# A change to a kernel

A Trainium2 kernel in Tile for eight cores. Each change is traced through the code before it is run; then its result is given, and at the end why.

## The reference

~~~python
import numpy as np
import jax
import jax.numpy as jnp
def _softmax(x, axis=-1):
    return jax.nn.softmax(x, axis=axis)
def _gelu(x):
    return jax.nn.gelu(x, approximate=True)
def _silu(x):
    return jax.nn.silu(x)
def _sigmoid(x):
    return jax.nn.sigmoid(x)
def _layernorm(x, axis=-1, eps=1e-05):
    m = jnp.mean(x, axis=axis, keepdims=True)
    v = jnp.var(x, axis=axis, keepdims=True)
    return (x - m) / jnp.sqrt(v + eps)
def _scatter_add(tgt, idx, src, axis=0):
    return tgt.at[idx].add(src)
def _segment_sum(src, seg, n):
    return jax.ops.segment_sum(src, seg, n)
kernel_name = 'mk_xattn_ffn_d1_seqx_r4_336b1c'
def setup_float32(seed: int=0):
    np.random.seed(seed)
    _w = jnp.asarray
    def _rec_inputs():
        import jax
        import jax.numpy as jnp
        _rk = jax.random.key(0)
        x = -0.0002928 + 1 * jax.random.normal(jax.random.fold_in(_rk, 1), (8, 256, 256), jnp.float32)
        _lenS = 256 - jax.random.randint(jax.random.fold_in(_rk, 7), (8,), 0, max(1, 256 // 4) + 1, jnp.int32)
        _lenS2 = 256 - jax.random.randint(jax.random.fold_in(_rk, 8), (8,), 0, max(1, 256 // 4) + 1, jnp.int32)
        _ctx_1024P = jax.random.normal(jax.random.fold_in(_rk, 11), (8, 16, 256), jnp.float32)
        _ctx_1024c = jax.random.dirichlet(jax.random.fold_in(_rk, 511), 0.3 * jnp.ones((16,), jnp.float32), (8, 256))
        _ctx_1024t = jnp.einsum('bsk,bkd->bsd', _ctx_1024c, _ctx_1024P)
        _ctx_1024t = _ctx_1024t * jax.lax.rsqrt(jnp.mean(jnp.square(_ctx_1024t)) + 1e-12) * 0.953939
        ctx_1024 = -1.39393e-06 + 0.999914 * (_ctx_1024t + 0.3 * jax.random.normal(jax.random.fold_in(_rk, 611), (8, 256, 256), jnp.float32))
        return (x, ctx_1024)
    x, ctx_1024 = _rec_inputs()
    def _L0_xattn_setup():
        import jax, jax.numpy as jnp
        import numpy as np
        E_PHI = 256
        E_F = 256
        HID = 256
        N_HEADS = 16
        HEAD_DIM = HID // N_HEADS
        key = jax.random.key(0)
        ks = jax.random.split(key, 9)
        B, S = (2, 512)
        s = 0.02
        return {'q': jax.random.normal(ks[0], (B, S, E_PHI), jnp.float32), 'k': jax.random.normal(ks[1], (B, S, E_PHI), jnp.float32), 'v': jax.random.normal(ks[2], (B, S, E_F), jnp.float32), 'W_q': jax.random.normal(ks[3], (E_PHI, HID), jnp.float32) * s, 'W_k': jax.random.normal(ks[4], (E_PHI, HID), jnp.float32) * s, 'W_v': jax.random.normal(ks[5], (E_F, HID), jnp.float32) * s, 'b_v': jax.random.normal(ks[6], (HID,), jnp.float32) * s, 'W_o': jax.random.normal(ks[7], (HID, E_F), jnp.float32) * s, 'b_o': jax.random.normal(ks[8], (E_F,), jnp.float32) * s}
    _L0_xattn_all = _L0_xattn_setup()
    _L0_xattn_in = {k: v for k, v in _L0_xattn_all.items() if k in ('W_q', 'W_k', 'W_v', 'b_v', 'W_o', 'b_o')}
    del _L0_xattn_all
    def _L0_ffn_setup():
        import jax, jax.numpy as jnp
        import numpy as np
        E = 8
        K = 2
        CAP_FACTOR = 1.0
        key = jax.random.key(0)
        k0, k1, k2, k3 = jax.random.split(key, 4)
        B, S, M, H = (4, 512, 256, 1024)
        x = jax.random.normal(k0, (B, S, M), jnp.float32)
        wg = jax.random.normal(k1, (M, E), jnp.float32) * 0.02
        w1 = jax.random.normal(k2, (E, M, H), jnp.float32) * 0.02
        b1 = jnp.zeros((E, H), jnp.float32)
        w2 = jax.random.normal(k3, (E, H, M), jnp.float32) * 0.02
        b2 = jnp.zeros((E, M), jnp.float32)
        return {'x': x, 'wg': wg, 'w1': w1, 'b1': b1, 'w2': w2, 'b2': b2}
    _L0_ffn_all = _L0_ffn_setup()
    _L0_ffn_in = {k: v for k, v in _L0_ffn_all.items() if k in ('wg', 'w1', 'b1', 'w2', 'b2')}
    del _L0_ffn_all
    return {'x': x, 'ctx_1024': ctx_1024, 'L0_xattn_W_q': _L0_xattn_in['W_q'], 'L0_xattn_W_k': _L0_xattn_in['W_k'], 'L0_xattn_W_v': _L0_xattn_in['W_v'], 'L0_xattn_b_v': _L0_xattn_in['b_v'], 'L0_xattn_W_o': _L0_xattn_in['W_o'], 'L0_xattn_b_o': _L0_xattn_in['b_o'], 'L0_ffn_wg': _L0_ffn_in['wg'], 'L0_ffn_w1': _L0_ffn_in['w1'], 'L0_ffn_b1': _L0_ffn_in['b1'], 'L0_ffn_w2': _L0_ffn_in['w2'], 'L0_ffn_b2': _L0_ffn_in['b2']}
def reference_float32(x, ctx_1024, L0_xattn_W_q, L0_xattn_W_k, L0_xattn_W_v, L0_xattn_b_v, L0_xattn_W_o, L0_xattn_b_o, L0_ffn_wg, L0_ffn_w1, L0_ffn_b1, L0_ffn_w2, L0_ffn_b2):
    import jax
    import jax.numpy as jnp
    def _L0_xattn_ref(q, k, v, W_q, W_k, W_v, b_v, W_o, b_o):
        import jax, jax.numpy as jnp
        import numpy as np
        E_PHI = 256
        E_F = 256
        HID = 256
        N_HEADS = 16
        HEAD_DIM = HID // N_HEADS
        B, S, _ = q.shape
        qh = (q @ W_q).reshape(B, S, N_HEADS, HEAD_DIM)
        kh = (k @ W_k).reshape(B, S, N_HEADS, HEAD_DIM)
        vh = (v @ W_v + b_v).reshape(B, S, N_HEADS, HEAD_DIM)
        scale = 1.0 / jnp.sqrt(jnp.float32(HEAD_DIM))
        scores = jnp.einsum('bihd,bjhd->bhij', qh, kh) * scale
        i = jnp.arange(S)[:, None]
        j = jnp.arange(S)[None, :]
        keep = (j < i) | (i == 0) & (j == 0)
        scores = jnp.where(keep, scores, jnp.float32(-jnp.inf))
        probs = jax.nn.softmax(scores, axis=-1)
        attn = jnp.einsum('bhij,bjhd->bihd', probs, vh).reshape(B, S, HID)
        return attn @ W_o + b_o
    def _L0_ffn_ref(x, wg, w1, b1, w2, b2):
        import jax, jax.numpy as jnp
        import numpy as np
        E = 8
        K = 2
        CAP_FACTOR = 1.0
        B, S, M = x.shape
        N = B * S
        capacity = int(CAP_FACTOR * K * N // E)
        xt = x.reshape(N, M)
        logits = xt @ wg
        scores = jax.nn.softmax(logits, axis=-1)
        topv, topi = jax.lax.top_k(scores, K)
        topv = topv / jnp.sum(topv, axis=-1, keepdims=True)
        masks = jax.nn.one_hot(topi.T, E, dtype=jnp.int32)
        flat = masks.reshape(K * N, E)
        locs = jnp.cumsum(flat, axis=0) - 1
        pos = jnp.sum(locs * flat, axis=-1).reshape(K, N).T
        valid = pos < capacity
        gate = topv * valid.astype(topv.dtype)
        pos_c = jnp.where(valid, pos, 0)
        xk = xt[:, None, :] * valid[..., None].astype(xt.dtype)
        disp = jnp.zeros((E, capacity, M), xt.dtype)
        disp = disp.at[topi, pos_c].add(xk)
        h = jax.nn.relu(jnp.einsum('ecm,emh->ech', disp, w1) + b1[:, None, :])
        y = jnp.einsum('ech,ehm->ecm', h, w2) + b2[:, None, :]
        out = jnp.sum(gate[..., None] * y[topi, pos_c], axis=1)
        return out.reshape(B, S, M)
    x = x + _L0_xattn_ref(_layernorm(x, axis=-1), ctx_1024, ctx_1024, L0_xattn_W_q, L0_xattn_W_k, L0_xattn_W_v, L0_xattn_b_v, L0_xattn_W_o, L0_xattn_b_o)
    x = x + _L0_ffn_ref(_layernorm(x, axis=-1), L0_ffn_wg, L0_ffn_w1, L0_ffn_b1, L0_ffn_w2, L0_ffn_b2)
    return x
_drawn_inputs = setup_float32
def setup_float32(seed=0):
    import zlib
    import numpy as np
    out = dict(_drawn_inputs(seed))
    spreads = {'L0_ffn_b1': (0.0, 0.1), 'L0_ffn_b2': (0.0, 0.1)}
    factors = {'L0_xattn_W_q': 7.937, 'L0_xattn_W_k': 7.055, 'L0_xattn_b_v': 4.772}
    for name, (base, spread) in spreads.items():
        noise = np.random.default_rng([zlib.crc32(name.encode()), seed]).standard_normal(out[name].shape)
        drawn = base * np.exp(spread * noise) if base else spread * noise
        out[name] = jnp.asarray(drawn.astype(out[name].dtype))
    for name, factor in factors.items():
        out[name] = (out[name] * factor).astype(out[name].dtype)
    return out
def setup_inputs():
    return {k: jnp.asarray(v).astype(jnp.bfloat16) for k, v in setup_float32(0).items()}
def reference(**inputs):
    out = reference_float32(**{k: v.astype(jnp.float32) for k, v in inputs.items()})
    return jax.tree.map(lambda v: v.astype(jnp.bfloat16), out)
~~~

## The kernel

This version passes the check below.

~~~python
import contextlib
import numpy as np
import ml_dtypes
import concourse.bass as bass
from concourse import mybir
from concourse.libnrt import PhysicalAddress, get_dma_mask_from_physical, logical_to_physical_core_id
BF = mybir.dt.bfloat16
F32 = mybir.dt.float32
I32 = mybir.dt.int32
U32 = mybir.dt.uint32
ET = mybir.EngineType
ALU = mybir.AluOpType
ACT = mybir.ActivationFunctionType
AX = mybir.AxisListType
R8 = ("core_a", "core_b", "hbm")
NEG = -1.0e30
C_ID, C_ON, C_KR, A_END = 0, 128, 256, 258
C_N0, C_N1, C_T0, C_T1, M_END = 0, 128, 256, 384, 512
C_US, C_IO, C_E8, C_END = 0, 128, 640, 648
def input_shard_spec():
    return {"x": (R8, None, None), "ctx_1024": (R8, None, None)}
def _tables():
    p = np.arange(128)[:, None]
    f = np.arange(128)[None, :]
    a = np.zeros((128, A_END), np.float32)
    a[:, C_ID:C_ID + 128] = p == f
    a[:, C_KR] = -(p[:, 0] % 32 == 16).astype(np.float32)
    a[:, C_ON:C_ON + 128] = 1.0
    m = np.zeros((128, M_END), np.float32)
    c = np.zeros((128, C_END), np.float32)
    strict = np.where(f < p, 0.0, NEG)
    first = strict.copy()
    first[0, 0] = 0.0
    m[:, C_N0:C_N0 + 128] = first
    m[:, C_N1:C_N1 + 128] = strict
    m[:, C_T0:C_T0 + 128] = first.T
    m[:, C_T1:C_T1 + 128] = strict.T
    c[:, C_US:C_US + 128] = p < f
    c[:, C_IO:C_IO + 512] = np.arange(512)[None, :] - 256.0
    c[:, C_E8:C_E8 + 8] = np.arange(8)[None, :]
    rank = np.zeros((8, 128, 8), np.float32)
    for r in range(8):
        rank[r, :, :r] = 1.0
    bf = ml_dtypes.bfloat16
    return a.astype(bf), m.astype(bf), c.astype(bf), rank
def kernel(tc, ins, outs):
    nc = tc.nc
    out = outs[0]
    V, S, G, T = nc.vector, nc.scalar, nc.gpsimd, nc.tensor
    atab, mtab, ctab, rtab = _tables()
    atab = nc.inline_tensor(atab, "atab")
    mtab = nc.inline_tensor(mtab, "mtab")
    ctab = nc.inline_tensor(ctab, "ctab")
    rtab = nc.inline_tensor(rtab, "rtab")
    with contextlib.ExitStack() as es:
        cp = es.enter_context(tc.tile_pool(name="consts", bufs=1))
        wp = es.enter_context(tc.tile_pool(name="weights", bufs=1))
        ap = es.enter_context(tc.tile_pool(name="acts", bufs=1))
        tp = es.enter_context(tc.tile_pool(name="tmp", bufs=2))
        ps = es.enter_context(tc.tile_pool(name="ps", bufs=1, space=bass.MemoryType.PSUM))
        def big(name, shape=(128, 512), dt=F32):
            return ps.tile(list(shape), dt, tag="w", bufs=4, name=name)
        def ex(name, shape=(128, 512), dt=F32):
            return ps.tile(list(shape), dt, tag="e", bufs=2, name=name)
        def one(name, shape=(128, 512), dt=F32):
            return ps.tile(list(shape), dt, tag="q", bufs=2, name=name)
        S.preload_act_table_set("natural_log_exp_and_others")
        x_sb = ap.tile([128, 2, 256], BF, name="x_sb")
        c_sb = ap.tile([128, 2, 256], BF, name="c_sb")
        cta = cp.tile([128, A_END], BF, name="cta")
        mt = cp.tile([128, M_END], BF, name="mt")
        ct = cp.tile([128, C_END], BF, name="ct")
        wraw = {n: wp.tile([128, 2, 256], BF, name="w" + n) for n in "qkvo"}
        ld = lambda n: ins["L0_xattn_W_" + n][:, :].rearrange("(k p) f -> p k f", p=128)
        rt = cp.tile([128, 8], F32, name="rt")
        brow = cp.tile([1, 256], BF, name="brow")
        bvb = cp.tile([128, 256], BF, name="bvb")
        wg = wp.tile([128, 2, 8], BF, name="wg")
        b1p = cp.tile([128, 128], BF, name="b1p")
        boT = cp.tile([128, 2], BF, name="boT")
        b2sb = cp.tile([8, 256], BF, name="b2sb")
        nc.sync.dma_start(out=x_sb[:], in_=ins["x"][0].rearrange("(a p) d -> p a d", p=128))
        nc.scalar.dma_start(out=c_sb[:], in_=ins["ctx_1024"][0].rearrange("(a p) d -> p a d", p=128))
        nc.sync.dma_start(out=cta[:], in_=atab[:, :])
        nc.sync.dma_start(out=wraw["q"][:], in_=ld("q"))
        nc.sync.dma_start(out=wraw["k"][:], in_=ld("k"))
        nc.sync.dma_start(out=mt[:], in_=mtab[:, :])
        nc.sync.dma_start(out=wg[:], in_=ins["L0_ffn_wg"][:, :].rearrange("(k p) e -> p k e", p=128))
        nc.sync.dma_start(out=wraw["v"][:], in_=ld("v"))
        nc.sync.dma_start(out=wraw["o"][:], in_=ld("o"))
        nc.sync.dma_start(out=bvb[:], in_=ins["L0_xattn_b_v"][:].unsqueeze(0).to_broadcast([128, 256]))
        nc.sync.dma_start(out=brow[:], in_=ins["L0_xattn_b_o"][:].unsqueeze(0))
        nc.sync.dma_start(out=boT[:], in_=ins["L0_xattn_b_o"][:].rearrange("(k p) -> p k", p=128))
        nc.sync.dma_start(out=ct[:], in_=ctab[:, :])
        nc.sync.dma_start(out=b2sb[:], in_=ins["L0_ffn_b2"][:, :])
        nc.sync.dma_start(out=b1p[0:64, :], in_=ins["L0_ffn_b1"][:, :].rearrange("e (t p) -> (e t) p", p=128))
        w1, w2 = [], []
        for e in range(8):
            a = wp.tile([128, 2, 1024], BF, name=f"w1_{e}")
            b = wp.tile([128, 8, 256], BF, name=f"w2_{e}")
            nc.sync.dma_start(out=a[:], in_=ins["L0_ffn_w1"][e].rearrange("(k p) h -> p k h", p=128))
            nc.sync.dma_start(out=b[:], in_=ins["L0_ffn_w2"][e].rearrange("(k p) h -> p k h", p=128))
            if e == 1:
                pid = nc.sync.partition_id()
                nc.sync.dma_start(out=rt[:], in_=rtab[bass.ds(pid, 1), :, :].rearrange("o p r -> (o p) r"))
            w1.append(a)
            w2.append(b)
        ident = cta[:, C_ID:C_ID + 128]
        ones = cta[:, C_ON:C_ON + 128]
        ustrict = ct[:, C_US:C_US + 128]
        zz = cp.tile([128, 512], BF, name="zz")
        wqp = wp.tile([128, 2, 16, 32], BF, name="wqp")
        wkp = wp.tile([128, 2, 16, 32], BF, name="wkp")
        krow = cp.tile([128, 1], F32, name="krow")
        eps = cp.tile([128, 1], F32, name="eps")
        mpad = ap.tile([128, 2, 16, 32], BF, name="mpad")
        va = ap.tile([128, 2, 16, 17], BF, name="va")
        xn = ap.tile([128, 2, 256], BF, name="xn")
        cT = ap.tile([128, 2, 256], BF, name="cT")
        xT = ap.tile([128, 2, 256], BF, name="xT")
        kb = ap.tile([128, 4, 256], BF, name="kb")
        qb = ap.tile([128, 4, 256], BF, name="qb")
        qb2 = ap.tile([128, 4, 256], BF, name="qb2")
        pT = ap.tile([128, 3, 16, 128], BF, name="pT")
        mtmp = ap.tile([128, 2, 2, 2, 4], F32, name="mtmp")
        crow = cp.tile([1, 16], F32, name="crow")
        vtmp = ap.tile([128, 2, 256], F32, name="vtmp")
        xrT = ap.tile([128, 2, 256], BF, name="xrT")
        woT = wp.tile([128, 2, 256], BF, name="woT")
        wgo = wp.tile([128, 2, 2, 8], BF, name="wgo")
        wgc = wp.tile([128, 2, 8], F32, name="wgc")
        wgh = wp.tile([128, 2, 2, 8], BF, name="wgh")
        acc = ap.tile([128, 2, 256], F32, name="acc")
        x2 = ap.tile([128, 2, 256], BF, name="x2")
        at = ap.tile([128, 2, 256], BF, name="at")
        aT = ap.tile([128, 2, 256], BF, name="aT")
        rden = ap.tile([128, 2, 16], F32, name="rden")
        mx = ap.tile([128, 2, 8], F32, name="mx")
        idx = ap.tile([128, 2, 8], U32, name="idx")
        rs2 = ap.tile([128, 2], F32, name="rs2")
        nmr = ap.tile([128, 2], F32, name="nmr")
        nm = ap.tile([128, 2], F32, name="nm")
        V.memset(zz[:], 0.0)
        V.memset(wqp[:], 0.0)
        V.memset(eps[:], 1e-5)
        G.memset(wkp[:], 0.0)
        G.memset(mpad[:], 0.0)
        G.memset(va[:, :, :, 16:17], 1.0)
        G.memset(b1p[64:128, :], 0.0)
        G.memset(crow[:, 0:8], 1.0)
        G.memset(crow[:, 8:16], 0.0)
        vcopy = lambda o, i: V.tensor_copy(out=o, in_=i)
        scopy = lambda o, i: S.copy(out=o, in_=i)
        def mask4(c):
            return mt[:, c:c + 128].unsqueeze(1).to_broadcast([128, 4, 128])
        def transp_t(w, src, t):
            for k in range(2):
                T.transpose(w[:, k, :], src[:, t, k * 128:(k + 1) * 128], ident)
        sched = tc.manual_schedule(engines={ET.PE, ET.DVE, ET.Activation})
        sched.__enter__()
        warm = big("warm")
        creg = {}
        for eng, et in ((T, ET.PE), (S, ET.Activation), (V, ET.DVE)):
            for v in (1, 2, 256):
                r = nc.alloc_register(et, f"c{v}_{et.name}")
                eng.reg_mov(r, v)
                creg[et, v] = r
        def dummy(n, cols=512):
            for i in range(n):
                T.matmul(warm[:, 0:cols], lhsT=zz[:, 0:128], rhs=zz[:, 0:cols], start=True, stop=True)
        dummy(5)
        mv1 = tp.tile([128, 2, 2], F32, name="mv1")
        for t in range(2):
            st = tp.tile([128, 6], F32, name=f"st1{t}", tag="st")
            V.bn_stats(out=st[:], in_=x_sb[:, t, :])
            V.bn_aggr(out=mv1[:, t, :], in_=st[:])
        rs1 = tp.tile([128, 2], F32, name="rs1")
        S.activation(out=rs1[:], in_=mv1[:, :, 1], func=ACT.Ln, bias=eps[:])
        S.activation(out=rs1[:], in_=rs1[:], func=ACT.Exp, scale=-0.5)
        cps_ = [ex(f"tpc{t}", (128, 2, 128), BF) for t in range(2)]
        for t in range(2):
            transp_t(cps_[t], c_sb, t)
        dummy(2)
        vcopy(cT[:, :, 0:128], cps_[0][:])
        scopy(cT[:, :, 128:256], cps_[1][:])
        V.tensor_copy(out=krow[:], in_=cta[:, C_KR:C_KR + 1])
        for t in range(2):
            V.tensor_scalar(out=xn[:, t, :], in0=x_sb[:, t, :], scalar1=mv1[:, t, 0:1], scalar2=rs1[:, t:t + 1], op0=ALU.subtract, op1=ALU.mult)
        V.tensor_scalar(out=wqp[:, :, :, 0:16], in0=wraw["q"][:].rearrange("p k (h c) -> p k h c", c=16), scalar1=0.25, scalar2=None, op0=ALU.mult)
        V.tensor_copy(out=wkp[:, :, :, 0:16], in_=wraw["k"][:].rearrange("p k (h c) -> p k h c", c=16))
        xps_ = [ex(f"tpx{t}", (128, 2, 128), BF) for t in range(2)]
        for t in range(2):
            transp_t(xps_[t], xn, t)
            (scopy if t else vcopy)(xT[:, :, t * 128:(t + 1) * 128], xps_[t][:])
        qps = [one(f"qps{i}", (128, 2, 256)) for i in range(2)]
        kps = [big(f"kps{i}") for i in range(2)]
        for q in range(4):
            for k in range(2):
                T.matmul(kps[q // 2][:, (q % 2) * 256:(q % 2 + 1) * 256], lhsT=wkp[:, k, 4 * q:4 * q + 4, :].rearrange("p h c -> p (h c)"), rhs=cT[:, k, :], start=(k == 0), stop=(k == 1))
        for q in range(4):
            for k in range(2):
                T.matmul(qps[q // 2][:, q % 2, :], lhsT=wqp[:, k, 4 * q:4 * q + 4, :].rearrange("p h c -> p (h c)"), rhs=xT[:, k, :], start=(k == 0 and q % 2 == 0), stop=(k == 1), skip_group_check=True)
        for hf in range(2):
            S.activation(out=kb[:, 2 * hf:2 * hf + 2, :].rearrange("p q t -> p (q t)"), in_=kps[hf][:], func=ACT.Identity, bias=krow[:])
        V.tensor_copy(out=qb[:, 0:2, :], in_=qps[0][:])
        S.copy(out=qb[:, 2:4, :], in_=qps[1][:])
        def vproj():
            vps = ex("vps", (128, 2, 256))
            for t in range(2):
                for k in range(2):
                    T.matmul(vps[:, t], lhsT=cT[:, k, t * 128:(t + 1) * 128], rhs=wraw["v"][:, k, :], start=(k == 0), stop=(k == 1))
            scopy(vtmp[:], vps[:])
            G.tensor_tensor(out=va[:, :, :, 0:16], in0=vtmp[:].rearrange("p t (h c) -> p t h c", c=16), in1=bvb[:].rearrange("p (h c) -> p h c", c=16).unsqueeze(1).to_broadcast([128, 2, 16, 16]), op=ALU.add)
        def pair(tiles, lhs, rhs, jp, mask):
            for q in range(4):
                for j2 in range(2):
                    P = slice(64 * jp + 32 * j2, 64 * jp + 32 * j2 + 32)
                    T.matmul(tiles[j2][:, q * 128:(q + 1) * 128], lhsT=lhs(P, q), rhs=rhs(P, q), start=(q == 0 or mask is None), stop=(mask is None), skip_group_check=True)
            if mask is not None:
                for j2 in range(2):
                    T.matmul(tiles[j2][:], lhsT=ident, rhs=mask4(mask), start=False, stop=True, skip_group_check=True)
            return [w[:].rearrange("p (q i) -> p q i", q=4) for w in tiles]
        def sunit(nm, t, jt, jp, mask):
            return pair([big(f"{nm}{jp}{j2}") for j2 in range(2)], lambda P, q: qb[P, q, t * 128:(t + 1) * 128], lambda P, q: kb[P, q, jt * 128:(jt + 1) * 128], jp, mask)
        def tunit(blk, kt, t, jp, mask, al):
            us = pair([al(f"t{blk}{jp}{j2}") for j2 in range(2)], lambda P, q: kb[P, q, kt * 128:(kt + 1) * 128], lambda P, q: qb2[P, q, t * 128:(t + 1) * 128], jp, mask)
            for j2 in range(2):
                S.activation(out=pT[:, blk].rearrange("p (q j) i -> p j q i", j=4)[:, 2 * jp + j2], in_=us[j2], func=ACT.Exp)
        mx4 = mpad[:].rearrange("p t (q j) c -> p t j q c", j=4)
        def addmax(t, jp, eng):
            P = slice(64 * jp, 64 * jp + 64)
            for q in range(4):
                T.matmul(qps[q // 2][P, q % 2, t * 128:(t + 1) * 128], lhsT=mpad[:, t, 4 * q + 2 * jp:4 * q + 2 * jp + 2, :].rearrange("p h c -> p (h c)"), rhs=ident, start=False, stop=True, skip_group_check=True)
            for i in range(2):
                eng(qb2[P, 2 * i:2 * i + 2, t * 128:(t + 1) * 128], qps[i][P, :, t * 128:(t + 1) * 128])
        def rmax(dst, u):
            V.tensor_reduce(out=dst, in_=u, axis=AX.X, op=ALU.max)
        def s0(jp):
            return sunit("s0_", 0, 0, jp, C_N0)
        def s1(jt, jp):
            return sunit(f"s1{jt}_", 1, jt, jp, C_N1 if jt else None)
        def max0(jp, us):
            for j2 in range(2):
                rmax(mx4[:, 0, 2 * jp + j2, :, 16], us[j2])
        def max1(jt, jp, us):
            for j2 in range(2):
                rmax(mtmp[:, jp, jt, j2], us[j2])
        def both1(jp):
            V.tensor_tensor(out=mx4[:, 1, 2 * jp:2 * jp + 2, :, 16], in0=mtmp[:, jp, 0], in1=mtmp[:, jp, 1], op=ALU.max)
        def t0(jp, al):
            tunit(0, 0, 0, jp, C_T0, al)
        def t1(jp, al):
            tunit(1, 0, 1, jp, None, al)
        def t2(jp, al):
            tunit(2, 1, 1, jp, C_T1, al)
        def small_setup():
            wsum = big("wsum", (128, 8))
            for k in range(2):
                T.matmul(wsum[:], lhsT=ones, rhs=wg[:, k, :], start=(k == 0), stop=(k == 1))
            V.scalar_tensor_tensor(out=wgc[:], in0=wsum[:].unsqueeze(1).to_broadcast([128, 2, 8]), scalar=-1.0 / 256, in1=wg[:], op0=ALU.mult, op1=ALU.add)
            V.tensor_copy(out=wgh[:, 0], in_=wgc[:])
            V.tensor_tensor(out=wgh[:, 1], in0=wgc[:], in1=wgh[:, 0], op=ALU.subtract)
        def xr_setup():
            xrp = ex("xrp", (128, 2, 256), BF)
            for t in range(2):
                for k in range(2):
                    T.transpose(xrp[:, k, t * 128:(t + 1) * 128], x_sb[:, t, k * 128:(k + 1) * 128], ident)
            scopy(xrT[:], xrp[:])
        def wo_setup():
            wop = ex("wop", (128, 2, 256), BF)
            for t in range(2):
                for k in range(2):
                    T.transpose(wop[:, k, t * 128:(t + 1) * 128], wraw["o"][:, t, k * 128:(k + 1) * 128], ident)
            scopy(woT[:], wop[:])
        small_setup()
        u = s1(0, 0)
        max1(0, 0, u)
        u = s0(0)
        max0(0, u)
        xr_setup()
        vproj()
        u = s0(1)
        max0(1, u)
        wo_setup()
        addmax(0, 0, scopy)
        u = s1(1, 0)
        max1(1, 0, u)
        both1(0)
        u = s1(0, 1)
        max1(0, 1, u)
        t0(0, ex)
        addmax(0, 1, scopy)
        u = s1(1, 1)
        max1(1, 1, u)
        both1(1)
        addmax(1, 0, scopy)
        t0(1, ex)
        addmax(1, 1, vcopy)
        t1(0, big)
        avp = {0: one("avp0")}
        lps = [avp[0][:, 304:312]]
        wgp = ex("wgp")[:, 0:16].rearrange("p (k e) -> p k e", k=2)
        def dummy2(n):
            for i in range(n):
                T.matmul(avp[0][:, 320:512], lhsT=zz[:, 0:128], rhs=zz[:, 0:192], start=True, stop=True, skip_group_check=True)
        def lps0(t):
            for i in range(4):
                kd, hl = i % 2, i // 2
                T.matmul(lps[t], lhsT=xrT[:, kd, t * 128:(t + 1) * 128], rhs=wgh[:, hl, kd, :], start=(i == 0), stop=False, skip_group_check=True)
                T.matmul(lps[t], lhsT=boT[:, kd:kd + 1].to_broadcast([128, 128]), rhs=wgh[:, hl, kd, :], start=False, stop=False, skip_group_check=True)
        for k in range(2):
            for i in range(4):
                kd, hl = i % 2, i // 2
                T.matmul(wgp[:, k], lhsT=woT[:, kd, k * 128:(k + 1) * 128], rhs=wgh[:, hl, kd, :], start=(i == 0 and k == 0), stop=(i == 3), skip_group_check=True)
        V.tensor_copy(out=wgo[:, 0], in_=wgp)
        V.tensor_tensor(out=wgo[:, 1], in0=wgp, in1=wgo[:, 0], op=ALU.subtract)
        t2(0, big)
        t1(1, ex)
        dummy2(5)
        avp[1] = one("avp1")
        lps.append(avp[1][:, 304:312])
        lps0(0)
        lps0(1)
        t2(1, big)
        dm = ex("dm")
        def dummy3(n):
            for i in range(n):
                T.matmul(dm[:], lhsT=zz[:, 0:128], rhs=zz[:], start=True, stop=True, skip_group_check=True)
        def av(t):
            a = avp[t]
            for j in range(4):
                for q in range(4):
                    h = 4 * q + j
                    o = a[:, h * 17:h * 17 + 17]
                    if t == 0:
                        T.matmul(o, lhsT=pT[:, 0, h, :], rhs=va[:, 0, h, :], start=False, stop=True, skip_group_check=True)
                    else:
                        T.matmul(o, lhsT=pT[:, 1, h, :], rhs=va[:, 0, h, :], start=False, stop=False, skip_group_check=True)
                        T.matmul(o, lhsT=pT[:, 2, h, :], rhs=va[:, 1, h, :], start=False, stop=True, skip_group_check=True)
        def norm(t):
            av4 = avp[t][:, 0:272].rearrange("p (h c) -> p h c", c=17)
            V.reciprocal(out=rden[:, t, :], in_=av4[:, :, 16])
            V.tensor_tensor(out=at[:, t].rearrange("p (h c) -> p h c", c=16), in0=av4[:, :, 0:16], in1=rden[:, t, :].unsqueeze(2).to_broadcast([128, 16, 16]), op=ALU.mult)
        def attT(t):
            w = ex(f"tpa{t}", (128, 2, 128), BF)
            transp_t(w, at, t)
            scopy(aT[:, :, t * 128:(t + 1) * 128], w[:])
        ow = {}
        def oproj0(t):
            w = ow[t] = big(f"ow{t}", (128, 2, 256))
            T.matmul(w[:, 0], lhsT=ident, rhs=x_sb[:, t], start=True, stop=False)
            T.matmul(w[:, 0], lhsT=ones[0:1, :], rhs=brow[:], start=False, stop=False)
        def oproj(t):
            for k in range(2):
                T.matmul(ow[t][:, 0], lhsT=aT[:, k, t * 128:(t + 1) * 128], rhs=wraw["o"][:, k, :], start=False, stop=(k == 1))
        def logits(t):
            for i in range(4):
                k, hl = i % 2, i // 2
                T.matmul(lps[t], lhsT=aT[:, k, t * 128:(t + 1) * 128], rhs=wgo[:, hl, k, :], start=False, stop=(i == 3), skip_group_check=True)
            V.max(out=mx[:, t, :], in_=lps[t])
            V.max_index(out=idx[:, t, :], in_max=mx[:, t, :], in_values=lps[t])
        mv2 = tp.tile([128, 2, 2], F32, name="mv2")
        def stats(t):
            st = tp.tile([128, 6], F32, name=f"st2{t}", tag="st")
            V.bn_stats(out=st[:], in_=ow[t][:, 0])
            V.bn_aggr(out=mv2[:, t, :], in_=st[:])
            G.tensor_scalar(out=nm[:, t:t + 1], in0=mv2[:, t, 0:1], scalar1=-1.0, scalar2=None, op0=ALU.mult)
            S.activation(out=rs2[:, t:t + 1], in_=mv2[:, t, 1:2], func=ACT.Ln, bias=eps[:])
            S.activation(out=rs2[:, t:t + 1], in_=rs2[:, t:t + 1], func=ACT.Exp, scale=-0.5)
        def norm2(t):
            S.activation(out=nmr[:, t:t + 1], in_=nm[:, t:t + 1], func=ACT.Copy, scale=rs2[:, t:t + 1])
            S.activation(out=x2[:, t], in_=ow[t][:, 0], func=ACT.Identity, scale=rs2[:, t:t + 1], bias=nmr[:, t:t + 1])
        dummy3(1)
        av(0)
        norm(0)
        oproj0(0)
        av(1)
        attT(0)
        norm(1)
        oproj0(1)
        dummy3(1)
        logits(0)
        oproj(0)
        attT(1)
        stats(0)
        dummy3(2)
        logits(1)
        oproj(1)
        norm2(0)
        def bank(name, tag, bufs, shape=(128, 2, 256), dt=F32):
            return ps.tile(list(shape), dt, tag={"h": "w", "d": "e", "y": "q"}[tag], bufs=bufs, name=name)
        e8 = ct[:, C_E8:C_E8 + 8].unsqueeze(1).unsqueeze(1).to_broadcast([128, 2, 2, 8])
        msk = ap.tile([128, 2, 2, 8], BF, name="msk")
        m12 = ap.tile([128, 2, 8], BF, name="m12")
        cum = ap.tile([128, 2, 2, 8], BF, name="cum")
        i4 = idx[:, :, 0:2].rearrange("p t k -> p k t").unsqueeze(3).to_broadcast([128, 2, 2, 8])
        V.tensor_tensor(out=msk[:], in0=e8, in1=i4, op=ALU.is_equal)
        V.tensor_tensor(out=cum[:], in0=e8, in1=i4, op=ALU.is_gt)
        V.tensor_tensor(out=m12[:], in0=msk[:, 0], in1=msk[:, 1], op=ALU.add)
        stats(1)
        yy = [bank(f"y{i}", "y", 2) for i in range(2)]
        for y in yy:
            T.matmul(y[:].rearrange("p a b -> p (a b)"), lhsT=zz[:, 0:128], rhs=zz[:], start=True, stop=True)
        ra = ex("ra")
        cb = ex("cb")
        lq = ra[:, 16:48].rearrange("p (k t e) -> p k t e", k=2, t=2)
        for k in range(2):
            for t in range(2):
                T.matmul(cb[:, 0:8], lhsT=ones, rhs=msk[:, k, t, :], start=(k == 0 and t == 0), stop=(k == 1 and t == 1), skip_group_check=True)
        for t in range(2):
            T.matmul(cb[:, 16:32], lhsT=ones, rhs=msk[:, :, t, :], start=(t == 0), stop=(t == 1), skip_group_check=True)
        for k in range(2):
            for t in range(2):
                T.matmul(cb[:, 8:16], lhsT=ones, rhs=cum[:, k, t, :], start=(k == 0 and t == 0), stop=(k == 1 and t == 1), skip_group_check=True)
        for k in range(2):
            T.matmul(ra[:, 8:16], lhsT=ones, rhs=msk[:, k, 0, :], start=(k == 0), stop=False, skip_group_check=True)
        for t in range(2):
            for k in range(2):
                T.matmul(ra[:, t * 8:t * 8 + 8], lhsT=ustrict, rhs=msk[:, k, t, :], start=False, stop=(k == 1), skip_group_check=True)
        T.matmul(ra[:, 16:48], lhsT=ustrict, rhs=msk[:].rearrange("p k t e -> p (k t e)"), start=True, stop=False, skip_group_check=True)
        T.matmul(lq[:, :, 1, :], lhsT=ones, rhs=msk[:, :, 0, :], start=False, stop=True, skip_group_check=True)
        lsel = ap.tile([128, 2, 8], F32, name="lsel")
        pe_ = [[ap.tile([128, 256], BF, name=f"pe{t}_{e}") for e in range(8)] for t in range(2)]
        def onehot(e):
            for t in range(2):
                o, i = pe_[t][e][:], ct[:, C_IO:C_IO + 256]
                if e >= 2:
                    o, i = (z.shape_from_register(V.shape_register(e)) for z in (o, i))
                V.tensor_scalar(out=o, in0=i, scalar1=lsel[:, t, e:e + 1], scalar2=None, op0=ALU.is_equal)
        ni = ap.tile([1, 16], I32, name="ni")
        V.tensor_tensor(out=ni[:], in0=cb[0:1, 0:16], in1=crow[:], op=ALU.max)
        V.scalar_tensor_tensor(out=lsel[:], in0=m12[:], scalar=-256.0, in1=ra[:, 0:16].rearrange("p (t e) -> p t e", t=2), op0=ALU.mult, op1=ALU.add)
        norm2(1)
        onehot(0)
        offc = ap.tile([128, 24], F32, name="offc")
        V.tensor_copy(out=offc[:], in_=cb[:, 8:32])
        lp = ap.tile([128, 2, 2, 8], F32, name="lp")
        V.tensor_copy(out=lp[:], in_=lq)
        onehot(1)
        why = "counts and prefix sums of the 512 local assignments"
        offv = None
        for eng, et in ((T, ET.PE), (S, ET.Activation), (V, ET.DVE)):
            _, nv = nc.values_load_multi_w_load_instructions(ni[0:1, 0:8], [et], min_val=1, max_val=256, skip_runtime_bounds_check_because=why)
            o1, o2, o256 = (creg[et, v] for v in (1, 2, 256))
            if et == ET.PE:
                pnv = nv
            for g in range(2):
                if et != ET.PE:
                    eng.move_shape([eng.shape_register(8 + 4 * g + i) for i in range(4)], [[(o1, nv[4 * g + i]), (o256, o2), (o1, o1), (o1, o1)] for i in range(4)])
            if et != ET.Activation:
                for g in range(2):
                    eng.move_shape([eng.shape_register(4 * g + i) for i in range(4)], [[(o1, nv[4 * g + i]), (o1, o1), (o1, o1), (o1, o1)] for i in range(4)])
            else:
                _, offv = nc.values_load_multi_w_load_instructions(ni[0:1, 8:16], [et], min_val=0, max_val=512, skip_runtime_bounds_check_because=why)
        _, offw = nc.values_load_multi_w_load_instructions(ni[0:1, 14:16], [ET.DVE], min_val=0, max_val=512, skip_runtime_bounds_check_because=why)
        onehot(2)
        cnt = ap.tile([128, 16], F32, name="cnt")
        G.tensor_copy(out=cnt[:], in_=offc[:, 8:24])
        call = ap.tile([128, 8, 16], F32, name="call")
        with tc.collective(replica_groups=[list(range(8))], shared_outs=[call[:]], sems=1) as cc:
            (recv,) = cc.sems
            inc = cc.remote_dma_broadcast_einops(call[:], cnt[:], remote_sem=recv, repeat="R p f -> S p R f")
            cc.wait_inc(recv, inc, acquire=[call[:]])
        df = ap.tile([128, 2], F32, name="df")
        rr = ap.tile([128, 2, 2], F32, name="rr")
        g1 = ap.tile([128, 2, 2], F32, name="g1")
        prod = ap.tile([128, 2, 2, 2, 8], F32, name="prod")
        ro = ap.tile([128, 2, 8], F32, name="ro")
        slot = ap.tile([128, 2, 2, 2], F32, name="slot")
        cw = ap.tile([128, 8, 16], F32, name="cw")
        gk = ap.tile([128, 2, 2], F32, name="gk")
        gm = ap.tile([128, 2, 2, 512], BF, name="gm")
        gte = ap.tile([128, 2, 8], BF, name="gte")
        gTe = ap.tile([8, 2, 128], BF, name="gTe")
        G.tensor_tensor(out=df[:], in0=mx[:, :, 1], in1=mx[:, :, 0], op=ALU.subtract)
        G.tensor_tensor(out=df[:], in0=df[:], in1=rs2[:], op=ALU.mult)
        G.tensor_tensor(out=ro[:], in0=lsel[:], in1=offc[:, 0:8].unsqueeze(1).to_broadcast([128, 2, 8]), op=ALU.add)
        G.tensor_tensor(out=prod[:, 0], in0=msk[:], in1=ro[:].unsqueeze(1).to_broadcast([128, 2, 2, 8]), op=ALU.mult)
        def addtree(z, n):
            while n > 1:
                n //= 2
                G.tensor_tensor(out=z(0, n), in0=z(0, n), in1=z(n, 2 * n), op=ALU.add)
        addtree(lambda a, b: prod[:, 0, :, :, a:b], 8)
        G.tensor_tensor(out=cw[:], in0=call[:], in1=rt[:].unsqueeze(2).to_broadcast([128, 8, 16]), op=ALU.mult)
        G.tensor_tensor(out=cw[:, :, 8:16], in0=cw[:, :, 8:16], in1=call[:, :, 0:8], op=ALU.add)
        addtree(lambda a, b: cw[:, a:b], 8)
        G.tensor_tensor(out=prod[:, 1], in0=lp[:], in1=cw[:, 0].rearrange("p (k e) -> p k e", k=2).unsqueeze(2).to_broadcast([128, 2, 2, 8]), op=ALU.add)
        G.tensor_tensor(out=prod[:, 1], in0=prod[:, 1], in1=msk[:], op=ALU.mult)
        addtree(lambda a, b: prod[:, 1, :, :, a:b], 8)
        G.tensor_scalar(out=gk[:], in0=prod[:, 1, :, :, 0], scalar1=512.0, scalar2=None, op0=ALU.is_lt)
        def gates():
            S.activation(out=rr[:, 1, :], in_=df[:], func=ACT.Exp)
            V.tensor_scalar(out=rr[:, 0, :], in0=rr[:, 1, :], scalar1=1.0, scalar2=None, op0=ALU.add)
            V.reciprocal(out=g1[:, 0, :], in_=rr[:, 0, :])
            V.tensor_tensor(out=g1[:, 1, :], in0=g1[:, 0, :], in1=rr[:, 1, :], op=ALU.mult)
            G.tensor_tensor(out=gk[:], in0=gk[:], in1=g1[:], op=ALU.mult)
            G.tensor_tensor(out=prod[:, 1], in0=msk[:], in1=gk[:].unsqueeze(3).to_broadcast([128, 2, 2, 8]), op=ALU.mult)
            G.tensor_tensor(out=gte[:], in0=prod[:, 1, 0], in1=prod[:, 1, 1], op=ALU.add)
        def gmat(t, k):
            V.tensor_scalar(out=gm[:, t, k, :], in0=ct[:, C_IO:C_IO + 512], scalar1=prod[:, 0, k, t, 0:1], scalar2=gk[:, k, t:t + 1], op0=ALU.is_equal, op1=ALU.mult)
            if k:
                V.tensor_tensor(out=gm[:, t, 0], in0=gm[:, t, 0], in1=gm[:, t, 1], op=ALU.add)
        xd = [ap.tile([128, 2, 256], BF, name=f"xd{e}") for e in range(8)]
        yT = [ap.tile([128, 768], BF, name=f"yT{m}") for m in range(2)]
        hT = [[ap.tile([128, 2, 256], BF, name=f"hT{i}_{hp}") for hp in range(4)] for i in range(2)]
        r1 = lambda eng, a, e: a.shape_from_register(eng.shape_register(e))
        r2 = lambda eng, a, e: a.shape_from_register(eng.shape_register(8 + e))
        def dispatch(e):
            d = bank(f"d{e}", "d", 2)
            for m in range(2):
                for t in range(2):
                    T.matmul(r1(T, d[:, m], e), lhsT=x2[:, t, m * 128:(m + 1) * 128], rhs=r1(T, pe_[t][e][:], e), start=(t == 0), stop=(t == 1), skip_group_check=True)
            if e == 0:
                S.activation(out=r2(S, xd[e][:], e), in_=r2(S, d[:], e), func=ACT.Copy)
            else:
                V.tensor_copy(out=r2(V, xd[e][:], e), in_=r2(V, d[:], e))
        def layer1(e):
            for hp in range(4):
                h = bank(f"h{e}_{hp}", "h", 4)
                c = e * 8 + 2 * hp
                sel = ident[:, c:c + 2].unsqueeze(2).to_broadcast([128, 2, 256])
                T.matmul(r2(T, h[:], e), lhsT=b1p[:], rhs=sel.shape_from_register(T.shape_register(16 + e)), start=True, stop=False, skip_group_check=True)
                for k in range(2):
                    for j in range(2):
                        ht = 2 * hp + j
                        T.matmul(r1(T, h[:, j], e), lhsT=w1[e][:, k, ht * 128:(ht + 1) * 128], rhs=r1(T, xd[e][:, k], e), start=False, stop=(k == 1), skip_group_check=True)
                if hp % 2:
                    S.activation(out=r2(S, hT[e % 2][hp][:], e), in_=r2(S, h[:], e), func=ACT.Relu)
                else:
                    V.tensor_scalar(out=r2(V, hT[e % 2][hp][:], e), in0=r2(V, h[:], e), scalar1=0.0, scalar2=None, op0=ALU.max)
        def layer2(e):
            ys = [yy[e % 2][:, m] for m in range(2)]
            if e >= 6:
                yb = bank(f"yb{e}", "d", 2, (128, 512))
                T.matmul(yb[:], lhsT=zz[:, 0:128], rhs=zz[:], start=True, stop=True, skip_group_check=True)
                ys[1] = yb[:, 0:256]
            for m in range(2):
                for ht in range(8):
                    T.matmul(r1(T, ys[m], e), lhsT=w2[e][:, ht, m * 128:(m + 1) * 128], rhs=r1(T, hT[e % 2][ht // 2][:, ht % 2], e), start=(ht == 0), stop=(ht == 7), skip_group_check=True)
            S.activation(out=yT[0][:, bass.ds(offv[e], 256)], in_=ys[0], func=ACT.Copy)
            if e < 6:
                S.activation(out=yT[1][:, bass.ds(offv[e], 256)], in_=ys[1], func=ACT.Copy)
            else:
                V.tensor_copy(out=yT[1][:, bass.ds(offw[e - 6], 256)], in_=ys[1])
        gT = ap.tile([128, 4, 256], BF, name="gT")
        def gtrans(t):
            gp = bank(f"gp{t}", "h", 4, (128, 1024), BF)
            for st in range(4):
                T.transpose(gp[:, st * 128:(st + 1) * 128], gm[:, t, 0, st * 128:(st + 1) * 128], ident)
            T.transpose(gp[0:8, 512:640], gte[:, t, :], ident)
            (scopy if t else vcopy)(gT[:, :, t * 128:(t + 1) * 128], gp[:, 0:512].rearrange("p (s c) -> p s c", s=4))
            (scopy if t else vcopy)(gTe[:, t, :], gp[0:8, 512:640])
        dispatch(0)
        for t in range(2):
            scopy(acc[:, t], ow[t][:, 0])
        dispatch(1)
        o1, o2, o256 = (creg[ET.PE, v] for v in (1, 2, 256))
        for g in range(2):
            T.move_shape([T.shape_register(8 + 4 * g + i) for i in range(4)], [[(o1, pnv[4 * g + i]), (o256, o2), (o1, o1), (o1, o1)] for i in range(4)])
            T.move_shape([T.shape_register(16 + 4 * g + i) for i in range(4)], [[(0, pnv[4 * g + i]), (o1, o2), (o1, o1), (o1, o1)] for i in range(4)])
        onehot(3)
        dispatch(2)
        layer1(0)
        onehot(4)
        for e in range(8):
            if e + 3 < 8:
                dispatch(e + 3)
            if e + 5 < 8:
                onehot(e + 5)
            if e == 3:
                gates()
            if 4 <= e < 6:
                gmat(e - 4, 0)
                gmat(e - 4, 1)
            if e + 1 < 8:
                layer1(e + 1)
            layer2(e)
        gtrans(0)
        gtrans(1)
        ysl = ap.tile([128, 4, 256], BF, name="ysl")
        for st in range(4):
            yp = bank(f"yp{st}", "h", 4, (128, 256), BF)
            for m in range(2):
                T.transpose(yp[:, m * 128:(m + 1) * 128], yT[m][:, st * 128:(st + 1) * 128], ident)
            (scopy if st % 2 else vcopy)(ysl[:, st], yp[:])
        fin = [ap.tile([128, 256], BF, name=f"fin{t}") for t in range(2)]
        every = [ap.tile([128, 8, 256], BF, name=f"every{t}") for t in range(2)]
        for t in range(2):
            G.memset(every[t][:], 0.0)
        for t in range(2):
            comb = bank(f"comb{t}", "d", 2, (128, 256))
            T.matmul(comb[:], lhsT=gTe[:, t, :], rhs=b2sb[:], start=True, stop=False)
            for st in range(4):
                T.matmul(comb[:], lhsT=gT[:, st, t * 128:(t + 1) * 128], rhs=ysl[:, st], start=False, stop=(st == 3))
            V.tensor_tensor(out=fin[t][:], in0=comb[:], in1=acc[:, t], op=ALU.add)
        sched.__exit__(None, None, None)
        with tc.collective(replica_groups=[list(range(8))], shared_outs=[every[0][:], every[1][:]], sems=2) as cc:
            for arm in tc.SwitchCoreId([ET.Pool], n=256):
                rank = arm.logical % 8
                chip = [logical_to_physical_core_id(arm.logical - rank + r, arm.node_id_4, trn_type="TRN2") for r in range(8)]
                masks = [get_dma_mask_from_physical(p, chip[0]) for p in chip]
                root = PhysicalAddress.from_phys(chip[0])
                for t in range(2):
                    cc.remote_dma(every[t][:, rank], fin[t][:], remote_sem=cc.sems[t], pid=root.pnc, routing_id=root.rid, dma_engine_mask=masks[rank])
                if rank == 0:
                    for t in range(2):
                        cc.wait_inc(cc.sems[t], sum(m.bit_count() for m in masks), acquire=[every[t][:]])
        for t in range(2):
            for h in range(2):
                (nc.sync if h else nc.scalar).dma_start(out=out[4 * h:4 * h + 4, t * 128:(t + 1) * 128, :].rearrange("r p d -> p r d"), in_=every[t][:, 4 * h:4 * h + 4])
~~~

## The check

Each version is built for the chip and then run in the instruction-level simulator with its race detector on. The run must end, and the outputs must be finite and agree with the reference within bounds. A version can fail by a data race, a semaphore race, a deadlock, NaN or inf, wrong values, a read of memory that it has not written, or a refusal by the build. The simulator fills memory that was never written with NaN and refuses most reads of bytes that still belong to an earlier tile. Tile gives a tile its slot at its first write; tiles of one tag take their slots in the order in which the code first writes them, while other ready work may be reordered; a deadlock over slots is found when the kernel is built. The race detector takes semaphore waits and drains, with what follows from them, as order. Queue order serves between TensorE's matmuls and transposes, except in the row-tile case below; on another engine it does not order a compute instruction's write after an earlier compute instruction's read, whatever the distance. It also counts as data races, when nothing orders them, two engines on one PSUM bank and 32-partition quadrant, reads included; two matmuls from different row tiles of one tiling mode into one bank and quadrant; and two Pool instructions in which different Q7 cores both read or both write the same 16 partitions, the cores being counted from each operand's start partition. A wait on an engine's compute instruction covers its earlier compute instructions. Most reads of SBUF or PSUM bytes last written under another tensor's name are refused, padding included.

## Change 1, to the kernel above

~~~diff
--- before.py
+++ after.py
@@ -73,12 +73,12 @@
         wraw = {n: wp.tile([128, 2, 256], BF, name="w" + n) for n in "qkvo"}
         ld = lambda n: ins["L0_xattn_W_" + n][:, :].rearrange("(k p) f -> p k f", p=128)
         rt = cp.tile([128, 8], F32, name="rt")
-        brow = cp.tile([1, 256], BF, name="brow")
+        bob = cp.tile([128, 256], BF, name="bob")
         bvb = cp.tile([128, 256], BF, name="bvb")
         wg = wp.tile([128, 2, 8], BF, name="wg")
         b1p = cp.tile([128, 128], BF, name="b1p")
         boT = cp.tile([128, 2], BF, name="boT")
-        b2sb = cp.tile([8, 256], BF, name="b2sb")
+        b2sb = cp.tile([128, 256], BF, name="b2sb")
         nc.sync.dma_start(out=x_sb[:], in_=ins["x"][0].rearrange("(a p) d -> p a d", p=128))
         nc.scalar.dma_start(out=c_sb[:], in_=ins["ctx_1024"][0].rearrange("(a p) d -> p a d", p=128))
         nc.sync.dma_start(out=cta[:], in_=atab[:, :])
@@ -89,10 +89,10 @@
         nc.sync.dma_start(out=wraw["v"][:], in_=ld("v"))
         nc.sync.dma_start(out=wraw["o"][:], in_=ld("o"))
         nc.sync.dma_start(out=bvb[:], in_=ins["L0_xattn_b_v"][:].unsqueeze(0).to_broadcast([128, 256]))
-        nc.sync.dma_start(out=brow[:], in_=ins["L0_xattn_b_o"][:].unsqueeze(0))
+        nc.sync.dma_start(out=bob[:], in_=ins["L0_xattn_b_o"][:].unsqueeze(0).to_broadcast([128, 256]))
         nc.sync.dma_start(out=boT[:], in_=ins["L0_xattn_b_o"][:].rearrange("(k p) -> p k", p=128))
         nc.sync.dma_start(out=ct[:], in_=ctab[:, :])
-        nc.sync.dma_start(out=b2sb[:], in_=ins["L0_ffn_b2"][:, :])
+        nc.sync.dma_start(out=b2sb[0:8, :], in_=ins["L0_ffn_b2"][:, :])
         nc.sync.dma_start(out=b1p[0:64, :], in_=ins["L0_ffn_b1"][:, :].rearrange("e (t p) -> (e t) p", p=128))
         w1, w2 = [], []
         for e in range(8):
@@ -147,6 +147,7 @@
         G.memset(mpad[:], 0.0)
         G.memset(va[:, :, :, 16:17], 1.0)
         G.memset(b1p[64:128, :], 0.0)
+        G.memset(b2sb[:], 0.0)
         G.memset(crow[:, 0:8], 1.0)
         G.memset(crow[:, 8:16], 0.0)
         vcopy = lambda o, i: V.tensor_copy(out=o, in_=i)
@@ -316,12 +317,12 @@
         V.tensor_tensor(out=wgo[:, 1], in0=wgp, in1=wgo[:, 0], op=ALU.subtract)
         t2(0, big)
         t1(1, ex)
-        dummy2(5)
+        t2(1, big)
+        dummy2(3)
         avp[1] = one("avp1")
         lps.append(avp[1][:, 304:312])
         lps0(0)
         lps0(1)
-        t2(1, big)
         dm = ex("dm")
         def dummy3(n):
             for i in range(n):
@@ -349,7 +350,7 @@
         def oproj0(t):
             w = ow[t] = big(f"ow{t}", (128, 2, 256))
             T.matmul(w[:, 0], lhsT=ident, rhs=x_sb[:, t], start=True, stop=False)
-            T.matmul(w[:, 0], lhsT=ones[0:1, :], rhs=brow[:], start=False, stop=False)
+            T.matmul(w[:, 0], lhsT=ident, rhs=bob[:], start=False, stop=False)
         def oproj(t):
             for k in range(2):
                 T.matmul(ow[t][:, 0], lhsT=aT[:, k, t * 128:(t + 1) * 128], rhs=wraw["o"][:, k, :], start=False, stop=(k == 1))
@@ -370,14 +371,14 @@
         def norm2(t):
             S.activation(out=nmr[:, t:t + 1], in_=nm[:, t:t + 1], func=ACT.Copy, scale=rs2[:, t:t + 1])
             S.activation(out=x2[:, t], in_=ow[t][:, 0], func=ACT.Identity, scale=rs2[:, t:t + 1], bias=nmr[:, t:t + 1])
-        dummy3(1)
         av(0)
         norm(0)
         oproj0(0)
+        oproj0(1)
+        dummy3(2)
         av(1)
         attT(0)
         norm(1)
-        oproj0(1)
         dummy3(1)
         logits(0)
         oproj(0)
@@ -471,7 +472,8 @@
         gk = ap.tile([128, 2, 2], F32, name="gk")
         gm = ap.tile([128, 2, 2, 512], BF, name="gm")
         gte = ap.tile([128, 2, 8], BF, name="gte")
-        gTe = ap.tile([8, 2, 128], BF, name="gTe")
+        gTe = ap.tile([128, 2, 128], BF, name="gTe")
+        G.memset(gTe[:], 0.0)
         G.tensor_tensor(out=df[:], in0=mx[:, :, 1], in1=mx[:, :, 0], op=ALU.subtract)
         G.tensor_tensor(out=df[:], in0=df[:], in1=rs2[:], op=ALU.mult)
         G.tensor_tensor(out=ro[:], in0=lsel[:], in1=offc[:, 0:8].unsqueeze(1).to_broadcast([128, 2, 8]), op=ALU.add)
@@ -549,7 +551,9 @@
                 T.transpose(gp[:, st * 128:(st + 1) * 128], gm[:, t, 0, st * 128:(st + 1) * 128], ident)
             T.transpose(gp[0:8, 512:640], gte[:, t, :], ident)
             (scopy if t else vcopy)(gT[:, :, t * 128:(t + 1) * 128], gp[:, 0:512].rearrange("p (s c) -> p s c", s=4))
-            (scopy if t else vcopy)(gTe[:, t, :], gp[0:8, 512:640])
+            (scopy if t else vcopy)(gTe[0:8, t, :], gp[0:8, 512:640])
+        for i in range(4):
+            T.matmul(yy[1][:].rearrange("p a b -> p (a b)"), lhsT=zz[:, 0:128], rhs=zz[:], start=True, stop=True)
         dispatch(0)
         for t in range(2):
             scopy(acc[:, t], ow[t][:, 0])
@@ -559,8 +563,8 @@
             T.move_shape([T.shape_register(8 + 4 * g + i) for i in range(4)], [[(o1, pnv[4 * g + i]), (o256, o2), (o1, o1), (o1, o1)] for i in range(4)])
             T.move_shape([T.shape_register(16 + 4 * g + i) for i in range(4)], [[(0, pnv[4 * g + i]), (o1, o2), (o1, o1), (o1, o1)] for i in range(4)])
         onehot(3)
+        layer1(0)
         dispatch(2)
-        layer1(0)
         onehot(4)
         for e in range(8):
             if e + 3 < 8:
~~~

### Trace

1. The diff, hunk by hunk.
- `brow` [1,256] becomes `bob` [128,256], and `b2sb` becomes [128,256].
- The b_o load is broadcast over 128 partitions. The b2 load now targets `b2sb[0:8, :]`.
- `G.memset(b2sb[:], 0.0)` is added among the Pool memsets.
- `t2(1, big)` moves ahead of the `dummy2` filler, which goes from 5 to 3. Tags w and q.
- `oproj0` adds `ident` x `bob` in place of `ones[0:1, :]` x `brow`.
- One `dummy3(1)` goes, `oproj0(1)` moves ahead of `av(1)`, and `dummy3(2)` is added. Tags e and w.
- `gTe` grows to 128 partitions with a Pool memset, and its evacuation writes `gTe[0:8, t, :]`.
- Four zero matmuls on `yy[1]` are added before `dispatch(0)`.
- `layer1(0)` moves ahead of `dispatch(2)`.

2. `bob`. The DMA writes all 128 partitions: `.unsqueeze(0).to_broadcast([128, 256])`, the same form as `bvb`. The matmul `lhsT=ident, rhs=bob[:]` yields ident.T @ bob = bob, so each output row gets b_o. The old product of a ones row and `brow` gave the same. It follows `start=True` on `w[:, 0]`, and `start=False` accumulates there. A [1,256] tile already reserved its 512 bytes on every partition, so space does not grow. The operand is bf16 in SBUF with matching partitions. This closes.

3. `b2sb`. Question: which write comes last on rows 0 to 7? The load `nc.sync.dma_start(out=b2sb[0:8, :], in_=ins["L0_ffn_b2"][:, :])` stands in the load block, before the weight loop. `G.memset(b2sb[:], 0.0)` stands later, after `G.memset(b1p[64:128, :], 0.0)`. The memset covers partitions 0 to 127, the eight loaded rows included. The two overlap, so Tile records a write-after-write dependency in code order: the memset waits for the DMA's completion and then writes zeros. Reordering of ready work does not apply, since the memset is not ready until the load has landed. The neighbouring `b1p` case is different: the DMA writes 0:64 and the memset 64:128, which are disjoint.

4. Does anything reload b2 afterwards? `b2sb` appears only in its declaration, that DMA, that memset and `T.matmul(comb[:], lhsT=gTe[:, t, :], rhs=b2sb[:], start=True, stop=False)`. No later write exists. Thus the `comb` term gate.T @ b2 is 0 for all 256 tokens on each core. It is written and finite, so no unwritten read arises, and the semaphore wait makes it no race.

5. Is b2 nonzero in the check's inputs? `_L0_ffn_setup` gives zeros, but the outer `setup_float32` has `'L0_ffn_b2': (0.0, 0.1)`. With base 0 it draws `spread * noise`, so b2 has standard deviation 0.1. The reference adds `b2[:, None, :]` inside y, then multiplies by the gate. For two valid experts with gates near 0.5 each, the lost term is about 0.1 x sqrt(0.25 + 0.25) = 0.07 per element. The output is x, of unit variance, plus attention and FFN terms. The relative error is therefore around 5 to 7 percent, and single elements are off by 0.2 or more. bf16 rounding is about 0.4 percent at most per element. The bound itself is not printed, but the loss is far over rounding.

6. Could the new memset hang? Pool waits for the b2 DMA on the sync queue. That queue's loads before it need nothing from Pool: they write fresh tiles. `crow` and the Pool add in `vproj` merely come later if Pool keeps code order. No cycle.

7. `t2(1, big)` moved. Tag w first writes remain: `t1(0, big)` takes two slots, `t2(0, big)` two, `t2(1, big)` two, then `ow0`, `ow1`. With four slots, `t2(1)` needs the `t1(0)` pair released, by exps that stand earlier on ScalarE. `wgp`, `t1(1, ex)`, `dm` keep their order on tag e. Tag q: `avp0` then `avp1`, replacing `qps`, whose last reads are the `addmax` copies, before `t1(0, big)`. Within `pair`, j2 = 0 and 1 are different row tiles but go to different banks. Nothing deadlocks.

8. `dummy2(3)` writes `avp[0][:, 320:512]` with `start=True`, then `lps0(0)` with i = 0 clears the bank's bits again and writes 304:312. `av(0)` writes columns 0:272 with `start=False` onto clear bits, which overwrites, as the Trainium skill's PSUM page states for flags 0. Since `dummy2` still precedes `lps0(0)`, the logits bits survive. `avp[1]` gets its own first clear in `lps0(1)`. Closed.

9. `oproj0(1)` before `av(1)`. `ow1` is in a w slot freed by `t2(0)`'s exps, already issued on ScalarE before `av(0)`'s work. Its accumulation stays open until `oproj(1)`; no other matmul touches that bank. `dm` is first written at `dummy3(2)`, still before `tpa0` and after the `t1(1, ex)` pair, so tag e keeps its order of first writes as before. Its last write, `dummy3(2)` after `stats(0)`, precedes `ra` and `cb`. Closed.

10. `gTe`. `G.memset(gTe[:], 0.0)` stands before both copies `gTe[0:8, t, :]`, so here the order is zero first, data second. Rows 8 to 127 are zero and rows 0 to 7 hold the transposed gates for both t. Contraction over 128 partitions is finite. The copies are PSUM to SBUF on ScalarE and VectorE, legal. This is the correct order, unlike step 3.

11. The `yy[1]` matmuls write zeros into a bank already zeroed, with `start=True, stop=True`. Its next matmul is in `layer2(1)` on the same TensorE queue, where matmuls complete in program order as the skill's TensorE page says. No reader stands before that. Closed.

12. `layer1(0)` before `dispatch(2)`. `h0_0` to `h0_3` need four w slots; `ow0` and `ow1` are released by the two `scopy(acc[:, t], ow[t][:, 0])`, after `norm2` reads, all earlier on ScalarE. `xd[0]` is written by `dispatch(0)`. Shape registers 8 to 23 are set by `T.move_shape` just above. VectorE runs `onehot(3)`, the evacuations of hp 0 and 2, then the `d2` copy, in the same relative order as TensorE. `d2` reuses `d0`'s e slot, already copied. In the loop, e = 0 issues `dispatch(3)`, a middle trip e = 3 `dispatch(6)`, and e = 7 only `layer2(7)`; all unchanged. No cycle.

13. Weighing: the one fault is step 3. It is certain on every schedule: the full-tile memset is ordered after the load and clears b2. The other moves close. The run should end with finite outputs that lack the gated b2 bias, so the forecast is wrong values. The remaining doubt is only the width of the unseen bound.

Verdict before the run: it gives wrong values (chance of passing: 4 in 100).

### Result

The version gave wrong values.

~~~text
AssertionError: relative error 6.966103e-02 > 2e-2
assert 0.06966102674708624 < 0.02
~~~

## Trying a fix

Step 3 found this fault: `G.memset(b2sb[:], 0.0)` comes after the load into `b2sb[0:8, :]` and clears it. Step 5's estimate of 5 to 7 percent fits the message's 6.966103e-02 against 2e-2. A repair can zero the tile before the load, keeping 128 partitions.

~~~diff
--- before.py
+++ after.py
@@ -93,4 +93,5 @@
         nc.sync.dma_start(out=boT[:], in_=ins["L0_xattn_b_o"][:].rearrange("(k p) -> p k", p=128))
         nc.sync.dma_start(out=ct[:], in_=ctab[:, :])
+        G.memset(b2sb[:], 0.0)
         nc.sync.dma_start(out=b2sb[0:8, :], in_=ins["L0_ffn_b2"][:, :])
         nc.sync.dma_start(out=b1p[0:64, :], in_=ins["L0_ffn_b1"][:, :].rearrange("e (t p) -> (e t) p", p=128))
@@ -148,5 +149,4 @@
         G.memset(va[:, :, :, 16:17], 1.0)
         G.memset(b1p[64:128, :], 0.0)
-        G.memset(b2sb[:], 0.0)
         G.memset(crow[:, 0:8], 1.0)
         G.memset(crow[:, 8:16], 0.0)
~~~

With the memset first in code order, the load waits for it and rows 0 to 7 keep b2, while rows 8 to 127 stay zero against the zero rows of `gTe`. The memset needs nothing earlier, so the sync queue's wait for Pool closes no cycle. No tile or slot changes. The remaining risk is a second fault among the moved matmuls that the value check did not show, which is small because the run ended with finite outputs. Chance of passing: 93 in 100.

The patched version passed the check.

The run confirms that the memset ahead of the load restores b2; the patched version was not run on a chip. The patch cures the fault and keeps every part of the change. It gives up only a little freedom: the b2 load, and the loads queued behind it on sync, now wait for that Pool memset. The change's other hunks were tested together, so none is proven alone. No other printed place has the slip.

## Why change 1 failed

The deciding rule is in the code and in Tile's tracking of accesses: overlapping writes to one tile keep code order, so the last of them decides the contents. Before the change `b2sb` was [8, 256] and the DMA was its only writer, so no order had to be right. A chip would be harmed too, since the same ordered program zeroes the same rows.

The trace in hindsight. The forecast of wrong values was right. Step 3 decided it and holds, with step 4 ruling out a reload and step 5 estimating the size, which the run bore out. Step 13's doubt about the bound is settled: it is 2e-2.

The other moves (steps 7 to 12) stand in the patched version, which passed, so those doubts about slots, accumulation and the `layer1(0)` move close for the simulator.

To carry over. When a tile that a DMA fills in part is widened and zeroed, check in code order that the full-tile memset precedes the partial load; a later overlapping memset is ordered after the load and erases it without any race.
